# First full version of a two-layer graph attention kernel: hand-synchronised engine programs, with fast and general paths chosen at run time

A Trainium2 kernel in raw Bass, reviewed for correctness before it was run.

## The reference

~~~python
import numpy as np
import jax
import jax.numpy as jnp
def _softmax(x, axis=-1):
    return jax.nn.softmax(x, axis=axis)
def _gelu(x):
    return jax.nn.gelu(x, approximate=True)
def _silu(x):
    return jax.nn.silu(x)
def _sigmoid(x):
    return jax.nn.sigmoid(x)
def _layernorm(x, axis=-1, eps=1e-05):
    m = jnp.mean(x, axis=axis, keepdims=True)
    v = jnp.var(x, axis=axis, keepdims=True)
    return (x - m) / jnp.sqrt(v + eps)
def _scatter_add(tgt, idx, src, axis=0):
    return tgt.at[idx].add(src)
def _segment_sum(src, seg, n):
    return jax.ops.segment_sum(src, seg, n)
kernel_name = 'mk_adj_preln_d2_adj_r2_26a72e'
def setup_inputs(seed: int=0):
    np.random.seed(seed)
    _w = jnp.asarray
    def _rec_inputs():
        import jax
        import jax.numpy as jnp
        _gk = jax.random.key(seed)
        x = -0.000929 + 1 * jax.random.normal(jax.random.fold_in(_gk, 1), (8192, 128), jnp.float32)
        _a = jax.random.bernoulli(jax.random.fold_in(_gk, 2), 0.00195312, (8192, 8192))
        _a = jnp.logical_or(_a, jnp.swapaxes(_a, -1, -2))
        _a = jnp.logical_or(_a, jnp.eye(8192, dtype=bool))
        adj = _a.astype(jnp.int32)
        return (x, adj)
    x, adj = _rec_inputs()
    def _L0_gnn_setup():
        import jax, jax.numpy as jnp
        import numpy as np
        N = 4096
        IN = 128
        OUT = 128
        THR = 0.0001
        ALPHA = 0.2
        NEG = -1000000000.0
        key = jax.random.key(seed)
        k1, k2, k3, k4 = jax.random.split(key, 4)
        inp = jax.random.normal(k1, (N, IN), jnp.float32)
        W = jax.random.normal(k2, (IN, OUT), jnp.float32) * (1.414 * np.sqrt(2.0 / (IN + OUT)))
        a = jax.random.normal(k3, (2 * OUT, 1), jnp.float32) * (1.414 * np.sqrt(2.0 / (2 * OUT + 1)))
        adj = jax.random.randint(k4, (N, N), 0, 2, jnp.int32)
        return {'input': inp, 'W': W, 'a': a, 'adj': adj, 'M': N}
    _L0_gnn_all = _L0_gnn_setup()
    _L0_gnn_in = {k: v for k, v in _L0_gnn_all.items() if k in ('W', 'a')}
    del _L0_gnn_all
    def _L1_gnn_setup():
        import jax, jax.numpy as jnp
        import numpy as np
        ALPHA = 0.2
        NEG_INF = -9000000000000000.0
        key = jax.random.key(seed)
        k1, k2, k3, k4 = jax.random.split(key, 4)
        N, F_IN, F_OUT = (4096, 128, 128)
        h = jax.random.normal(k1, (N, F_IN), dtype=jnp.float32)
        adj = jax.random.randint(k2, (N, N), 0, 2, dtype=jnp.int32)
        W = jax.random.normal(k3, (F_IN, F_OUT), dtype=jnp.float32) * (1.414 / np.sqrt(F_IN))
        a = jax.random.normal(k4, (2 * F_OUT, 1), dtype=jnp.float32) * (1.414 / np.sqrt(2 * F_OUT))
        return {'h': h, 'adj': adj, 'W': W, 'a': a}
    _L1_gnn_all = _L1_gnn_setup()
    _L1_gnn_in = {k: v for k, v in _L1_gnn_all.items() if k in ('W', 'a')}
    del _L1_gnn_all
    return {'x': x, 'adj': adj, 'L0_gnn_W': _L0_gnn_in['W'], 'L0_gnn_a': _L0_gnn_in['a'], 'L1_gnn_W': _L1_gnn_in['W'], 'L1_gnn_a': _L1_gnn_in['a']}
def reference(x, adj, L0_gnn_W, L0_gnn_a, L1_gnn_W, L1_gnn_a):
    import jax
    import jax.numpy as jnp
    def _L0_gnn_ref(input, W, a, adj, M):
        import jax, jax.numpy as jnp
        import numpy as np
        N = 4096
        IN = 128
        OUT = 128
        THR = 0.0001
        ALPHA = 0.2
        NEG = -1000000000.0
        h = input @ W
        a_src = a[:OUT, 0]
        a_dst = a[OUT:, 0]
        e = jax.nn.leaky_relu((h[:M] @ a_src)[:, None] + (h @ a_dst)[None, :], negative_slope=ALPHA)
        valid = (adj[:M] > 0) & (h.sum(axis=1) != 0)[None, :]
        att = jax.nn.softmax(jnp.where(valid, e, NEG), axis=1)
        att = jnp.where(valid, att, 0.0)
        L = valid.sum(axis=1).astype(h.dtype)
        top = att.max(axis=1)
        attention = jnp.where(att >= THR, att, 0.0) * L[:, None]
        attention = jnp.where((top > THR)[:, None], attention, 0.0)
        h_prime = attention @ h
        return jax.nn.elu(h[:M] + h_prime)
    def _L1_gnn_ref(h, adj, W, a):
        import jax, jax.numpy as jnp
        import numpy as np
        ALPHA = 0.2
        NEG_INF = -9000000000000000.0
        Wh = h @ W
        F_out = W.shape[1]
        e_src = Wh @ a[:F_out, 0]
        e_dst = Wh @ a[F_out:, 0]
        e = jax.nn.leaky_relu(e_src[:, None] + e_dst[None, :], negative_slope=ALPHA)
        attention = jax.nn.softmax(jnp.where(adj > 0, e, NEG_INF), axis=1)
        h_prime = attention @ Wh
        return h_prime
    h = jnp.maximum(_layernorm(x, axis=-1), 0.0)
    x = x + _L0_gnn_ref(h, L0_gnn_W, L0_gnn_a, adj, 8192)
    h = jnp.maximum(_layernorm(x, axis=-1), 0.0)
    x = x + _L1_gnn_ref(h, adj, L1_gnn_W, L1_gnn_a)
    return x
_drawn_inputs = setup_inputs
def setup_inputs(seed=0):
    import zlib
    import numpy as np
    out = dict(_drawn_inputs(seed))
    spreads = {}
    factors = {'L1_gnn_a': 8.0}
    for name, (base, spread) in spreads.items():
        noise = np.random.default_rng([zlib.crc32(name.encode()), seed]).standard_normal(out[name].shape)
        drawn = base * np.exp(spread * noise) if base else spread * noise
        out[name] = jnp.asarray(drawn.astype(out[name].dtype))
    for name, factor in factors.items():
        out[name] = (out[name] * factor).astype(out[name].dtype)
    return out
~~~

## The kernel

A first version; none has passed the check yet.

The kernel computes two pre-normalised graph attention layers over 8192 nodes in raw engine blocks with hand-written semaphores. For each layer, `prepare` does the layernorm, the projection and the scores, and a flag read at run time picks one of two `attend` bodies. The fast body replaces the per-edge exponential by row functions, `max(row2 * r, d_row)` in layer 0 and a folded max/min form in layer 1. The general body probes a row maximum and exponentiates each chunk. Each body is a software pipeline of four lead steps, a hardware loop of ten trips with six steps each, and three tail steps.

~~~python
from contextlib import ExitStack
import concourse.bass as bass
from concourse import mybir
ALU = mybir.AluOpType
ACT = mybir.ActivationFunctionType
AX = mybir.AxisListType
F32 = mybir.dt.float32
I32 = mybir.dt.int32
N = 8192
F = 128
P = 128
T = N // P
FZ = F + 1
ALPHA = 0.2
THR = 1e-4
EPS = 1e-5
CH = 2048
NC = N // CH
SLOTS = 2
ADJS = 3
ACCS = 3
UJ = 8
U = T // UJ
UC = U // NC
Q = 16
QT = T // Q
QN = QT * P
UN = 6
LEAD = 4
LOOPS = (T - LEAD) // UN
DVE_UNITS = [[], [1, 5]]
FAST_SPREAD = 85.0
SHIFT = 30.0
MARGIN = 0.01
SMALL = 1e-30
NEVER = 1e30
def kernel_program(nc, x, adj, W0, a0, W1, a1, out):
    ctx = ExitStack()
    def sb(name, shape, dt=F32):
        return ctx.enter_context(nc.sbuf_tensor(name, shape, dt))
    def ps(name, cols):
        return ctx.enter_context(nc.psum_tensor(name, [P, cols], F32))
    sems = {}
    def sem(name):
        if name not in sems:
            sems[name] = ctx.enter_context(nc.semaphore(name))
        return sems[name]
    with ctx:
        d_row = sb("d_row", [P, N])
        row2 = sb("row2", [P, N])
        h_all = sb("h_all", [P, T, FZ])
        weights = [sb(f"weights{i}", [P, N]) for i in range(SLOTS)]
        adj_buf = [sb(f"adj_buf{i}", [P, CH], I32) for i in range(ADJS)]
        wT = [sb(f"wT{i}", [P, UJ * P]) for i in range(2)]
        ident = sb("ident", [P, P])
        ones = sb("ones", [P, P])
        minus_half = sb("minus_half", [P, 1])
        W_sb = sb("W_sb", [P, F])
        a_two = sb("a_two", [P, 2])
        a_dst_cols = sb("a_dst_cols", [P, P])
        mean_row = sb("mean_row", [P, F])
        h_sums = sb("h_sums", [P, Q])
        h_mean = sb("h_mean", [P, 1])
        sd_col = sb("sd_col", [P, T, 2])
        D_col = sb("D_col", [P, T])
        r_col = sb("r_col", [P, T])
        lin = sb("lin", [P, T])
        d_max = sb("d_max", [P, Q])
        d_min = sb("d_min", [P, Q])
        inv_any = sb("inv_any", [P, Q])
        top = sb("top", [P, 1])
        low = sb("low", [P, 1])
        base = sb("base", [P, 1])
        exp_bias = sb("exp_bias", [P, 3])
        flag = sb("flag", [P, 3])
        flag_i = sb("flag_i", [P, 1], I32)
        z_part = sb("z_part", [P, SLOTS, NC])
        cnt_part = sb("cnt_part", [P, SLOTS, NC])
        v_part = sb("v_part", [P, NC])
        v_top = sb("v_top", [P, 4])
        neg_m = sb("neg_m", [P, SLOTS])
        z_sum = sb("z_sum", [P, UN])
        n_edges = sb("n_edges", [P, UN])
        theta = sb("theta", [P, UN])
        scale = sb("scale", [P, UN])
        empty = sb("empty", [P, UN])
        x_res = sb("x_res", [P, ACCS, F])
        h_res = sb("h_res", [P, ACCS, F])
        y = sb("y", [P, F])
        y_exp = sb("y_exp", [P, F])
        x_out = sb("x_out", [P, ACCS, F])
        turn = [ps(f"turn{i}", UJ * P) for i in range(2)]
        acc = [ps(f"acc{i}", 512) for i in range(ACCS)]
        spare = ps("spare", 512)
        x_mid = nc.dram_tensor("x_mid", [N, F], F32, kind="Internal").ap()
        h_mid = nc.dram_tensor("h_mid", [N, F], F32, kind="Internal").ap()
        def constants():
            made = sem("constants_made")
            with nc.Block() as block:
                @block.gpsimd
                def _(pool):
                    nc.gpsimd.memset(ident[:], 0.0).then_inc(made, 1)
                    pool.wait_ge(made, 1)
                    nc.gpsimd.affine_select(out=ident[:], in_=ident[:], compare_op=ALU.not_equal, fill=1.0,
                                            base=0, pattern=[[-1, P]], channel_multiplier=1).then_inc(made, 1)
                @block.vector
                def _(dve):
                    nc.vector.memset(ones[:], 1.0)
                    nc.vector.memset(minus_half[:], -0.5)
        def prepare(layer, x_in, W_in, a_in):
            first = layer == 0
            x_all = weights[0][:].rearrange("p (t f) -> p t f", f=F)
            hn = weights[1][:].rearrange("p (t f) -> p t f", f=F)
            mean_diag = row2[:, 0:F]
            hnT = [row2[:, (1 + i) * QN:(2 + i) * QN] for i in range(2)]
            hT = [row2[:, (3 + i) * QN:(4 + i) * QN] for i in range(2)]
            inv = row2[:, 5 * QN:6 * QN]
            st = row2[:, 6 * QN:6 * QN + 6 * T].rearrange("p (t k) -> p t k", k=6)
            r0 = 8 * QN
            mean, var, rstd, tmp, tmp2 = [row2[:, r0 + i * T:r0 + (i + 1) * T] for i in range(5)]
            x_view = x_in.rearrange("(t p) f -> p t f", p=P)
            h_view = h_mid.rearrange("(t p) f -> p t f", p=P)
            h_stored = sem(f"p{layer}_h_stored")
            hn_ps = [turn[0][:, i * QN:(i + 1) * QN] for i in range(2)]
            h_ps = [turn[1][:, i * QN:(i + 1) * QN] for i in range(2)]
            hT_ps, d_ps, sum_ps, s_ps = acc[0], acc[1], acc[2], spare
            n = f"p{layer}_"
            x_loaded = [sem(n + f"x_loaded{i}") for i in range(4)]
            w_loaded = sem(n + "w_loaded")
            chain = sem(n + "vector_chain")
            a_cols = sem(n + "a_cols_ready")
            var_ready = sem(n + "var_ready")
            std_ready = sem(n + "std_ready")
            hn_ready = sem(n + "hn_ready")
            hn_turned = sem(n + "hn_turned")
            hnT_ready = sem(n + "hnT_ready")
            hT_done = sem(n + "hT_done")
            hT_ready = sem(n + "hT_ready")
            h_done = sem(n + "h_done")
            d_done = sem(n + "d_done")
            h_kept = sem(n + "h_kept")
            d_kept = sem(n + "d_kept")
            diag_ready = sem(n + "diag_ready")
            mean_done = sem(n + "mean_done")
            with nc.Block() as block:
                @block.sync
                def _(sp):
                    for i in range(4):
                        c = slice(i * T // 4, (i + 1) * T // 4)
                        sp.dma_start(x_all[:, c, :], x_view[:, c, :]).then_inc(x_loaded[i], 16)
                    sp.dma_start(W_sb[:], W_in).then_inc(w_loaded, 16)
                    sp.dma_start(a_two[:, 0:1], a_in[0:F, :]).then_inc(w_loaded, 16)
                    sp.dma_start(a_two[:, 1:2], a_in[F:2 * F, :]).then_inc(w_loaded, 16)
                    if first:
                        for q in range(Q):
                            sp.wait_ge(h_kept, q + 1)
                            sp.dma_start(h_view[:, q * QT:(q + 1) * QT, :], h_all[:, q * QT:(q + 1) * QT, 0:F])\
                                .then_inc(h_stored, 16)
                        sp.wait_ge(h_stored, 16 * Q)
                @block.vector
                def _(dve):
                    links = [0]
                    def link(ins):
                        links[0] += 1
                        ins.then_inc(chain, 1)
                        dve.wait_ge(chain, links[0])
                    for i in range(4):
                        dve.wait_ge(x_loaded[i], 16)
                        for t in range(i * T // 4, (i + 1) * T // 4):
                            last = nc.vector.bn_stats(st[:, t, :], x_all[:, t, :])
                    link(last)
                    link(nc.vector.tensor_tensor(mean, st[:, :, 1], st[:, :, 4], ALU.add))
                    link(nc.vector.tensor_scalar(mean, mean, 0.5, None, ALU.mult))
                    link(nc.vector.tensor_tensor(tmp, st[:, :, 1], st[:, :, 4], ALU.subtract))
                    link(nc.vector.tensor_tensor(tmp, tmp, tmp, ALU.mult))
                    link(nc.vector.tensor_tensor(var, st[:, :, 2], st[:, :, 5], ALU.add))
                    link(nc.vector.scalar_tensor_tensor(var, tmp, F / 4.0, var, ALU.mult, ALU.add))
                    nc.vector.tensor_scalar(var, var, 1.0 / F, EPS, ALU.mult, ALU.add).then_inc(var_ready, 1)
                    dve.wait_ge(std_ready, 1)
                    link(nc.vector.reciprocal(rstd, tmp2))
                    link(nc.vector.tensor_tensor(tmp, rstd, rstd, ALU.mult))
                    link(nc.vector.tensor_tensor(tmp, tmp, var, ALU.mult))
                    link(nc.vector.tensor_scalar(tmp, tmp, -0.5, 1.5, ALU.mult, ALU.add))
                    link(nc.vector.tensor_tensor(rstd, rstd, tmp, ALU.mult))
                    for t in range(T):
                        ins = nc.vector.tensor_scalar(hn[:, t, :], x_all[:, t, :], mean[:, t:t + 1], rstd[:, t:t + 1],
                                                      ALU.subtract, ALU.mult)
                        if t % QT == QT - 1:
                            ins.then_inc(hn_ready, 1)
                        if t == QT - 1:
                            dve.wait_ge(w_loaded, 48)
                            nc.vector.tensor_scalar(a_dst_cols[:], ones[:], a_two[:, 1:2], None, ALU.mult)\
                                .then_inc(a_cols, 1)
                    for q in range(Q):
                        cols = slice(q * QN, (q + 1) * QN)
                        dve.wait_ge(h_done, q + 1)
                        nc.vector.tensor_copy(h_all[:, q * QT:(q + 1) * QT, 0:F],
                                              h_ps[q % 2].rearrange("p (t f) -> p t f", f=F)).then_inc(h_kept, 1)
                        dve.wait_ge(d_done, q + 1)
                        nc.vector.tensor_reduce(d_max[:, q:q + 1], d_ps[:, 0:QN], AX.X, ALU.max)
                        nc.vector.tensor_reduce(d_min[:, q:q + 1], d_ps[:, 0:QN], AX.X, ALU.min)
                        if first:
                            link(nc.vector.tensor_scalar(inv, sum_ps[:, 0:QN], 0.0, None, ALU.is_equal, ALU.max,
                                                         accum_out=inv_any[:, q:q + 1]))
                            nc.vector.scalar_tensor_tensor(d_row[:, cols], inv, -NEVER, d_ps[:, 0:QN],
                                                           ALU.mult, ALU.add).then_inc(d_kept, 1)
                        else:
                            nc.vector.tensor_copy(d_row[:, cols], d_ps[:, 0:QN]).then_inc(d_kept, 1)
                    link(nc.vector.tensor_copy(sd_col[:], s_ps[:, 0:2 * T].rearrange("p (t k) -> p t k", k=2)))
                    link(nc.vector.tensor_reduce(top[:], d_max[:], AX.X, ALU.max))
                    link(nc.vector.tensor_reduce(low[:], d_min[:], AX.X, ALU.min))
                    link(nc.vector.tensor_scalar(base[:], low[:], -1.0, None, ALU.add))
                    link(nc.vector.tensor_scalar(exp_bias[:, 0:1], top[:], -1.0, SHIFT, ALU.mult, ALU.add))
                    link(nc.vector.tensor_scalar(exp_bias[:, 1:2], top[:], -ALPHA, SHIFT, ALU.mult, ALU.add))
                    link(nc.vector.tensor_scalar(exp_bias[:, 2:3], top[:], ALPHA - 1.0, None, ALU.mult))
                    link(nc.vector.tensor_scalar(lin[:], sd_col[:, :, 0], top[:, 0:1], 0.0, ALU.add, ALU.max))
                    link(nc.vector.tensor_tensor(flag[:, 0:1], top[:], low[:], ALU.subtract))
                    link(nc.vector.tensor_scalar(flag[:, 2:3], flag[:, 0:1], FAST_SPREAD, None, ALU.is_gt))
                    if first:
                        link(nc.vector.tensor_reduce(flag[:, 1:2], inv_any[:], AX.X, ALU.max))
                        link(nc.vector.tensor_tensor(flag[:, 2:3], flag[:, 2:3], flag[:, 1:2], ALU.max))
                    link(nc.vector.tensor_copy(flag_i[:], flag[:, 2:3]))
                    if not first:
                        dve.wait_ge(hT_ready, Q)
                        link(nc.vector.tensor_reduce(h_mean[:], h_sums[:], AX.X, ALU.add))
                        nc.vector.tensor_scalar(mean_diag, ident[:], h_mean[:, 0:1], 1.0 / N, ALU.mult, ALU.mult)\
                            .then_inc(diag_ready, 1)
                        dve.wait_ge(mean_done, 1)
                        nc.vector.tensor_copy(mean_row[:], hT_ps[:, 0:F])
                @block.scalar
                def _(act):
                    act.wait_ge(var_ready, 1)
                    nc.scalar.activation(tmp2, var, ACT.Sqrt).then_inc(std_ready, 1)
                    for q in range(Q):
                        act.wait_ge(hn_turned, q + 1)
                        if q >= 2:
                            act.wait_ge(h_done, q - 1)
                        nc.scalar.activation(hnT[q % 2], hn_ps[q % 2], ACT.Relu).then_inc(hnT_ready, 1)
                        act.wait_ge(hT_done, q + 1)
                        if q >= 2:
                            act.wait_ge(d_done, q - 1)
                        nc.scalar.activation(hT[q % 2], hT_ps[:, 0:QN], ACT.Identity,
                                             accum_out=h_sums[:, q:q + 1]).then_inc(hT_ready, 1)
                @block.tensor
                def _(pe):
                    def turn_hn(q):
                        pe.wait_ge(hn_ready, q + 1)
                        if q >= 2:
                            pe.wait_ge(hnT_ready, q - 1)
                        for i in range(QT):
                            last = nc.tensor.transpose(hn_ps[q % 2][:, i * P:(i + 1) * P], hn[:, q * QT + i, :], ident[:])
                        last.then_inc(hn_turned, 1)
                    def products(q):
                        pe.wait_ge(hnT_ready, q + 1)
                        if q >= 1:
                            pe.wait_ge(hT_ready, q)
                        nc.tensor.matmul(hT_ps[:, 0:QN], W_sb[:], hnT[q % 2], start=True, stop=True).then_inc(hT_done, 1)
                        if q >= 2:
                            pe.wait_ge(h_kept, q - 1)
                        for i in range(QT):
                            last = nc.tensor.matmul(h_ps[q % 2][:, i * F:(i + 1) * F], hnT[q % 2][:, i * P:(i + 1) * P],
                                                    W_sb[:], start=True, stop=True)
                        last.then_inc(h_done, 1)
                    def scores(q):
                        pe.wait_ge(hT_ready, q + 1)
                        if q >= 1:
                            pe.wait_ge(d_kept, q)
                        if q == 0:
                            pe.wait_ge(a_cols, 1)
                        nc.tensor.matmul(d_ps[:, 0:QN], a_dst_cols[:], hT[q % 2], start=True, stop=True)
                        if first:
                            nc.tensor.matmul(sum_ps[:, 0:QN], ones[:], hT[q % 2], start=True, stop=True)
                        for i in range(QT):
                            t = q * QT + i
                            last = nc.tensor.matmul(s_ps[:, 2 * t:2 * t + 2], hT[q % 2][:, i * P:(i + 1) * P], a_two[:],
                                                    start=True, stop=True)
                        last.then_inc(d_done, 1)
                    turn_hn(0)
                    pe.wait_ge(w_loaded, 48)
                    for q in range(Q):
                        if q + 1 < Q:
                            turn_hn(q + 1)
                        products(q)
                        if q >= 1:
                            scores(q - 1)
                    scores(Q - 1)
                    if not first:
                        pe.wait_ge(diag_ready, 1)
                        nc.tensor.matmul(hT_ps[:, 0:F], ones[:], mean_diag, start=True, stop=True)\
                            .then_inc(mean_done, 1)
        def attend(layer, general, x_in, x_to):
            first = layer == 0
            n = f"a{layer}_"
            folded = not first and not general
            LK = 2 * NC if general else NC
            COLS = FZ if folded else F
            adj_loaded = [sem(n + f"adj_loaded{i}") for i in range(ADJS)]
            row_link = sem(n + "row_link")
            row_done = sem(n + "row_functions_done")
            adj_used = sem(n + "adj_used")
            adj_counted = sem(n + "adj_counted")
            probe_link = sem(n + "probe_link")
            probed = sem(n + "chunk_probed")
            m_ready = sem(n + "m_ready")
            lrelu_link = sem(n + "lrelu_link")
            lrelu_done = sem(n + "lrelu_done")
            e_ready = sem(n + "e_ready")
            formed = sem(n + "factored_formed")
            thresholded = sem(n + "thresholded")
            turned = sem(n + "unit_turned")
            by_act = sem(n + "wT_by_act")
            by_dve = sem(n + "wT_by_dve")
            summed = sem(n + "unit_summed")
            acc_read = sem(n + "acc_read")
            y_exp_ready = sem(n + "y_exp_ready")
            rest_link = sem(n + "rest_link")
            rest_ready = sem(n + "rest_ready")
            res_loaded = [sem(n + f"res_loaded{i}") for i in range(ACCS)]
            out_ready = sem(n + "out_ready")
            stored = [sem(n + f"stored{i}") for i in range(ACCS)]
            tile_link = sem(n + "tile_link")
            finish_link = sem(n + "finish_link")
            TILE_LINKS = 7
            FINISH_LINKS = 4
            RES = 32 if first else 16
            dve_units = [] if general else DVE_UNITS[layer]
            act_units = [u for u in range(U) if u not in dve_units]
            x_view = x_in.rearrange("(t p) f -> t p f", p=P)
            h_view = h_mid.rearrange("(t p) f -> t p f", p=P)
            out_view = x_to.rearrange("(t p) f -> t p f", p=P)
            adj_view = adj.rearrange("(t p) (c n) -> t p c n", p=P, n=CH)
            def chunk(c):
                return slice(c * CH, (c + 1) * CH)
            def steps(eng, step):
                for st in range(LEAD):
                    step(0, st)
                with eng.Fori(0, LOOPS) as it:
                    for r in range(UN):
                        step(it, LEAD + r)
                for st in range(LEAD + LOOPS * UN, T + 3):
                    step(0, st)
            def wait(eng, sm, it, per_step, value):
                if value > 0:
                    eng.wait_ge(sm, it * (UN * per_step) + value)
            def runs(st, lag):
                return 0 <= st - lag < T
            def wait_adj(eng, it, st, i):
                no = st * LK + i
                eng.wait_ge(adj_loaded[no % ADJS], it * (UN * LK // ADJS * 16) + (no // ADJS + 1) * 16)
            def wait_slot(eng, it, st, c):
                wait(eng, turned, it, U, (st - SLOTS) * U + (c + 1) * UC if st >= SLOTS else 0)
            def wait_moved(eng, it, st, u):
                if u < 0:
                    st, u = st - 1, u + U
                if u in dve_units:
                    wait(eng, by_dve, it, len(dve_units),
                         (st - 1) * len(dve_units) + dve_units.index(u) + 1 if st >= 1 else 0)
                else:
                    wait(eng, by_act, it, len(act_units),
                         (st - 1) * len(act_units) + act_units.index(u) + 1 if st >= 1 else 0)
            with nc.Block() as block:
                @block.sync
                def _(sp):
                    def step(it, st):
                        for i in range(LK):
                            if runs(st, 0):
                                no = st * LK + i
                                wait(sp, adj_used, it, LK, no - ADJS + 1)
                                if first and not general:
                                    wait(sp, adj_counted, it, LK, no - ADJS + 1)
                                sp.dma_start(adj_buf[no % ADJS][:], adj_view[it * UN + st, :, i % NC, :])\
                                    .then_inc(adj_loaded[no % ADJS], 16)
                            if i == 2 and runs(st, 3):
                                b = (st - 3) % ACCS
                                wait(sp, out_ready, it, 1, st - 2)
                                sp.dma_start(out_view[it * UN + (st - 3)], x_out[:, b]).then_inc(stored[b], 16)
                            if i == 3 and runs(st, 1):
                                b = (st - 1) % ACCS
                                wait(sp, out_ready, it, 1, st - ACCS)
                                sp.dma_start(x_res[:, b], x_view[it * UN + (st - 1)]).then_inc(res_loaded[b], 16)
                                if first:
                                    sp.dma_start(h_res[:, b], h_view[it * UN + (st - 1)]).then_inc(res_loaded[b], 16)
                    steps(sp, step)
                    for b in range(ACCS):
                        sp.wait_ge(stored[b], 16 * len(range(b, T, ACCS)))
                @block.gpsimd
                def _(pool):
                    def step(it, st):
                        if not (first and runs(st, 2)):
                            return
                        b = (st - 2) % ACCS
                        wait(pool, y_exp_ready, it, 1, st - 1)
                        nc.gpsimd.tensor_scalar(y_exp[:], y_exp[:], 1.0, -1.0, ALU.min, ALU.add).then_inc(rest_link, 1)
                        wait(pool, rest_link, it, 1, st - 1)
                        nc.gpsimd.tensor_tensor(x_res[:, b], y_exp[:], x_res[:, b], ALU.add).then_inc(rest_ready, 1)
                    steps(pool, step)
                @block.scalar
                def _(act):
                    def move_unit(it, st, u):
                        if runs(st, 1) and u in act_units:
                            wait(act, turned, it, U, (st - 1) * U + u + 1)
                            wait(act, summed, it, U, (st - 1) * U + u - 1)
                            nc.scalar.activation(wT[u % 2][:], turn[u % 2][:], ACT.Relu if folded else ACT.Identity)\
                                .then_inc(by_act, 1)
                    def count(it, st, c):
                        wait_adj(act, it, st, c)
                        wait_slot(act, it, st, c)
                        if c == 0:
                            wait(act, m_ready, it, 1, st - SLOTS + 1)
                        no = st * LK + c
                        nc.scalar.activation(weights[st % SLOTS][:, chunk(c)], adj_buf[no % ADJS][:], ACT.Sign,
                                             bias=minus_half[:, 0:1], accum_out=cnt_part[:, st % SLOTS, c:c + 1])\
                            .then_inc(adj_counted, 1)
                    def step(it, st):
                        for c in range(NC):
                            if first and not general and runs(st, 0):
                                count(it, st, c)
                            for u in range(c * UC, (c + 1) * UC):
                                move_unit(it, st, u)
                            if first and c == 1 and runs(st, 2):
                                wait(act, acc_read, it, 1, st - 1)
                                wait(act, rest_link, it, 1, st - 2)
                                nc.scalar.activation(y_exp[:], y[:], ACT.Exp).then_inc(y_exp_ready, 1)
                        if general and runs(st, 0):
                            wait(act, m_ready, it, 1, st + 1)
                            for c in range(NC):
                                w = weights[st % SLOTS][:, chunk(c)]
                                wait(act, lrelu_done, it, NC, st * NC + c + 1)
                                nc.scalar.activation(w, w, ACT.Exp, bias=neg_m[:, st % SLOTS:st % SLOTS + 1])\
                                    .then_inc(e_ready, 1)
                    if not general:
                        row = weights[0] if first else row2
                        nc.scalar.activation(r_col[:], lin[:], ACT.Exp, scale=ALPHA - 1.0)
                        if first:
                            nc.scalar.activation(row2[:], d_row[:], ACT.Exp, scale=ALPHA, bias=exp_bias[:, 1:2])\
                                .then_inc(row_link, 1)
                            act.wait_ge(row_link, 1)
                            nc.scalar.activation(d_row[:], d_row[:], ACT.Exp, bias=exp_bias[:, 0:1])\
                                .then_inc(row_done, 1)
                        else:
                            nc.scalar.activation(D_col[:], sd_col[:, :, 1], ACT.Exp, scale=ALPHA,
                                                 bias=exp_bias[:, 1:2]).then_inc(row_link, 1)
                            nc.scalar.activation(d_row[:], d_row[:], ACT.Exp, scale=1.0 - ALPHA,
                                                 bias=exp_bias[:, 2:3]).then_inc(row_done, 1)
                    steps(act, step)
                @block.tensor
                def _(pe):
                    def turn_unit(it, st, u):
                        if u % UC == 0:
                            c = u // UC
                            if first:
                                wait(pe, thresholded, it, NC, (st - 1) * NC + c + 1)
                            else:
                                wait(pe, adj_used, it, LK, (st - 1) * LK + LK - NC + c + 1)
                        wait_moved(pe, it, st, u - 2)
                        for b in range(UJ):
                            j = (u * UJ + b) * P
                            last = nc.tensor.transpose(turn[u % 2][:, b * P:(b + 1) * P],
                                                       weights[(st - 1) % SLOTS][:, j:j + P], ident[:])
                        last.then_inc(turned, 1)
                    def sum_unit(it, st, u):
                        wait_moved(pe, it, st, u)
                        if u == 0:
                            wait(pe, acc_read, it, 1, st - ACCS)
                        for b in range(UJ):
                            j = u * UJ + b
                            last = nc.tensor.matmul(acc[(st - 1) % ACCS][:, 0:COLS], wT[u % 2][:, b * P:(b + 1) * P],
                                                    h_all[:, j, 0:COLS], start=(j == 0), stop=(j == T - 1))
                        last.then_inc(summed, 1)
                    def step(it, st):
                        if runs(st, 1):
                            for u in range(U + 1):
                                if u < U:
                                    turn_unit(it, st, u)
                                if u >= 1:
                                    sum_unit(it, st, u - 1)
                    if folded:
                        pe.wait_ge(row_link, 3)
                    steps(pe, step)
                @block.vector
                def _(dve):
                    def link(ins, sm, it, per_step, value):
                        ins.then_inc(sm, 1)
                        wait(dve, sm, it, per_step, value)
                    def tlink(ins, it, st, i):
                        link(ins, tile_link, it, TILE_LINKS, st * TILE_LINKS + i)
                    def flink(ins, it, st, i):
                        link(ins, finish_link, it, FINISH_LINKS, (st - 2) * FINISH_LINKS + i)
                    def move_unit(it, st, u):
                        if runs(st, 1) and u in dve_units:
                            wait(dve, turned, it, U, (st - 1) * U + u + 1)
                            wait(dve, summed, it, U, (st - 1) * U + u - 1)
                            if folded:
                                nc.vector.tensor_scalar(wT[u % 2][:], turn[u % 2][:], 0.0, None, ALU.max)\
                                    .then_inc(by_dve, 1)
                            else:
                                nc.vector.tensor_copy(wT[u % 2][:], turn[u % 2][:]).then_inc(by_dve, 1)
                    def row_scalar(cols, it, st):
                        return cols[:, bass.ds(it * UN + st, 1)]
                    def probe(it, st, c):
                        w = weights[st % SLOTS][:, chunk(c)]
                        wait_adj(dve, it, st, c)
                        wait_slot(dve, it, st, c)
                        nc.vector.scalar_tensor_tensor(w, adj_buf[(st * LK + c) % ADJS][:], 0.0, row2[:, chunk(c)],
                                                       ALU.is_gt, ALU.mult).then_inc(adj_used, 1)
                        wait(dve, adj_used, it, LK, st * LK + c + 1)
                        nc.vector.tensor_reduce(v_part[:, c:c + 1], w, AX.X, ALU.max).then_inc(probe_link, 1)
                        wait(dve, probe_link, it, NC, st * NC + c + 1)
                        nc.vector.tensor_scalar(w, w, 0.0, None, ALU.is_gt, ALU.add,
                                                accum_out=cnt_part[:, st % SLOTS, c:c + 1]).then_inc(probed, 1)
                    def shift(it, st):
                        wait(dve, probed, it, NC, (st + 1) * NC)
                        tlink(nc.vector.tensor_reduce(v_top[:, 0:1], v_part[:], AX.X, ALU.max), it, st, 1)
                        tlink(nc.vector.tensor_scalar(v_top[:, 1:2], v_top[:, 0:1], base[:, 0:1], None, ALU.add),
                              it, st, 2)
                        tlink(nc.vector.tensor_tensor(v_top[:, 2:3], v_top[:, 1:2],
                                                      sd_col[:, bass.ds(it * UN + st, 1), 0], ALU.add), it, st, 3)
                        tlink(nc.vector.scalar_tensor_tensor(v_top[:, 3:4], v_top[:, 2:3], ALPHA, v_top[:, 2:3],
                                                             ALU.mult, ALU.max), it, st, 4)
                        nc.vector.tensor_scalar(neg_m[:, st % SLOTS:st % SLOTS + 1], v_top[:, 3:4], -1.0, -MARGIN,
                                                ALU.mult, ALU.add).then_inc(m_ready, 1)
                    def lrelu(it, st, c):
                        w = weights[st % SLOTS][:, chunk(c)]
                        nc.vector.tensor_scalar(w, d_row[:, chunk(c)], sd_col[:, bass.ds(it * UN + st, 1), 0], None,
                                                ALU.add).then_inc(lrelu_link, 1)
                        wait(dve, lrelu_link, it, NC, st * NC + c + 1)
                        nc.vector.scalar_tensor_tensor(w, w, ALPHA, w, ALU.mult, ALU.max).then_inc(lrelu_done, 1)
                    def mask_general(it, st, c):
                        w = weights[st % SLOTS][:, chunk(c)]
                        wait_adj(dve, it, st, NC + c)
                        wait(dve, e_ready, it, NC, st * NC + c + 1)
                        nc.vector.scalar_tensor_tensor(w, adj_buf[(st * LK + NC + c) % ADJS][:], 0.0, w, ALU.max, ALU.min,
                                                       accum_out=z_part[:, st % SLOTS, c:c + 1]).then_inc(adj_used, 1)
                    def form(it, st, c):
                        w = weights[st % SLOTS][:, chunk(c)]
                        wait_slot(dve, it, st, c)
                        wait(dve, adj_counted, it, NC, st * NC + c + 1)
                        nc.vector.scalar_tensor_tensor(w, row2[:, chunk(c)], row_scalar(r_col, it, st),
                                                       d_row[:, chunk(c)], ALU.mult, ALU.max).then_inc(formed, 1)
                    def mask(it, st, c):
                        w = weights[st % SLOTS][:, chunk(c)]
                        wait(dve, formed, it, NC, st * NC + c + 1)
                        nc.vector.scalar_tensor_tensor(w, adj_buf[(st * LK + c) % ADJS][:], 0.0, w, ALU.is_gt, ALU.mult,
                                                       accum_out=z_part[:, st % SLOTS, c:c + 1]).then_inc(adj_used, 1)
                    def form_masked(it, st, c):
                        wait_adj(dve, it, st, c)
                        wait_slot(dve, it, st, c)
                        nc.vector.scalar_tensor_tensor(weights[st % SLOTS][:, chunk(c)], d_row[:, chunk(c)],
                                                       row_scalar(r_col, it, st), adj_buf[(st * LK + c) % ADJS][:],
                                                       ALU.max, ALU.min).then_inc(adj_used, 1)
                    def row_sums(it, st):
                        b = slice(st % UN, st % UN + 1)
                        wait(dve, adj_used, it, LK, (st + 1) * LK)
                        if first:
                            tlink(nc.vector.tensor_reduce(n_edges[:, b], cnt_part[:, st % SLOTS, :], AX.X, ALU.add),
                                  it, st, 5)
                            if not general:
                                nc.vector.tensor_scalar(n_edges[:, b], n_edges[:, b], 0.5, N / 2.0, ALU.mult, ALU.add)\
                                    .then_inc(m_ready, 1)
                        ins = nc.vector.tensor_reduce(z_sum[:, b], z_part[:, st % SLOTS, :], AX.X, ALU.add)
                        if first:
                            tlink(ins, it, st, 6)
                            tlink(nc.vector.tensor_scalar(theta[:, b], z_sum[:, b], THR, None, ALU.mult), it, st, 7)
                        else:
                            ins.then_inc(tile_link, 3)
                            wait(dve, tile_link, it, TILE_LINKS, (st + 1) * TILE_LINKS)
                    def threshold(it, st, c):
                        w = weights[st % SLOTS][:, chunk(c)]
                        nc.vector.scalar_tensor_tensor(w, w, theta[:, st % UN:st % UN + 1], w, ALU.is_ge, ALU.mult)\
                            .then_inc(thresholded, 1)
                    def finish(it, st):
                        g = st - 2
                        a = acc[g % ACCS]
                        b = slice(g % UN, g % UN + 1)
                        z = a[:, F:FZ] if folded else z_sum[:, b]
                        wait(dve, summed, it, U, (g + 1) * U)
                        flink(nc.vector.tensor_scalar(scale[:, b], z, SMALL, None, ALU.max), it, st, 1)
                        flink(nc.vector.reciprocal(scale[:, b], scale[:, b]), it, st, 2)
                        no = g // ACCS
                        wait(dve, res_loaded[g % ACCS], it, 0, 0)
                        dve.wait_ge(res_loaded[g % ACCS], it * (UN // ACCS * RES) + (no + 1) * RES)
                        if first:
                            flink(nc.vector.tensor_tensor(scale[:, b], scale[:, b], n_edges[:, b], ALU.mult), it, st, 3)
                            wait(dve, y_exp_ready, it, 1, g)
                            nc.vector.scalar_tensor_tensor(y[:], a[:, 0:F], scale[:, b], h_res[:, g % ACCS],
                                                           ALU.mult, ALU.add).then_inc(acc_read, 1)
                            return
                        if no >= 1:
                            dve.wait_ge(stored[g % ACCS], it * (UN // ACCS * 16) + no * 16)
                        flink(nc.vector.tensor_scalar(empty[:, b], z, 0.0, None, ALU.is_le), it, st, 3)
                        nc.vector.scalar_tensor_tensor(x_out[:, g % ACCS], a[:, 0:F], scale[:, b], x_res[:, g % ACCS],
                                                       ALU.mult, ALU.add).then_inc(acc_read, 1)
                        wait(dve, acc_read, it, 1, g + 1)
                        nc.vector.scalar_tensor_tensor(x_out[:, g % ACCS], mean_row[:], empty[:, b], x_out[:, g % ACCS],
                                                       ALU.mult, ALU.add).then_inc(out_ready, 1)
                    def finish_elu(it, st):
                        g = st - 2
                        wait(dve, rest_ready, it, 1, g + 1)
                        if g >= ACCS:
                            dve.wait_ge(stored[g % ACCS], it * (UN // ACCS * 16) + g // ACCS * 16)
                        nc.vector.scalar_tensor_tensor(x_out[:, g % ACCS], y[:], 0.0, x_res[:, g % ACCS],
                                                       ALU.max, ALU.add).then_inc(out_ready, 1)
                    def step(it, st):
                        makes, finishes = runs(st, 0), runs(st, 2)
                        if general:
                            if makes:
                                for c in range(NC):
                                    probe(it, st, c)
                                shift(it, st)
                                for c in range(NC):
                                    lrelu(it, st, c)
                                for c in range(NC):
                                    mask_general(it, st, c)
                                row_sums(it, st)
                                if first:
                                    for c in range(NC):
                                        threshold(it, st, c)
                            if finishes:
                                finish(it, st)
                                if first:
                                    finish_elu(it, st)
                            return
                        if makes and first:
                            form(it, st, 0)
                        for c in range(NC):
                            if makes and first:
                                if c + 1 < NC:
                                    form(it, st, c + 1)
                                mask(it, st, c)
                            elif makes:
                                form_masked(it, st, c)
                            for u in range(c * UC, (c + 1) * UC):
                                move_unit(it, st, u)
                            if c == 0 and finishes:
                                finish(it, st)
                        if makes and first:
                            row_sums(it, st)
                            for c in range(NC):
                                threshold(it, st, c)
                        if first and finishes:
                            finish_elu(it, st)
                    if general:
                        nc.vector.tensor_scalar(row2[:], d_row[:], base[:, 0:1], 0.0, ALU.subtract, ALU.max)\
                            .then_inc(row_link, 1)
                        dve.wait_ge(row_link, 1)
                    elif first:
                        dve.wait_ge(row_done, 1)
                    else:
                        dve.wait_ge(row_link, 1)
                        D = D_col[:].rearrange("p (t o) -> p t o", o=1)
                        nc.vector.tensor_tensor(h_all[:, :, 0:F], h_all[:, :, 0:F], D.to_broadcast([P, T, F]), ALU.mult)\
                            .then_inc(row_link, 1)
                        nc.vector.tensor_copy(h_all[:, :, F:FZ], D).then_inc(row_link, 1)
                        dve.wait_ge(row_done, 1)
                    steps(dve, step)
        constants()
        for layer, x_in, W_in, a_in, x_to in ((0, x, W0, a0, x_mid), (1, x_mid, W1, a1, out)):
            prepare(layer, x_in, W_in, a_in)
            wide = nc.values_load(flag_i[0:1, 0:1], min_val=0, max_val=1)
            with nc.If(wide > 0):
                attend(layer, True, x_in, x_to)
            with nc.Else():
                attend(layer, False, x_in, x_to)
_INS = ['x', 'adj', 'L0_gnn_W', 'L0_gnn_a', 'L1_gnn_W', 'L1_gnn_a']
_OUTS = [((8192, 128), 'float32')]
def kernel(**inputs):
    import numpy as _np
    import concourse.bacc as _bacc
    from concourse import mybir as _mybir
    from concourse.bass_utils import run_bass_kernel_spmd as _run
    nc = _bacc.Bacc("TRN2", target_bir_lowering=False, num_devices=1)
    arrays, args = {}, []
    for name in _INS:
        a = _np.ascontiguousarray(inputs[name])
        arrays[f"in_{name}_dram"] = a
        args.append(nc.dram_tensor(f"in_{name}_dram", a.shape, _mybir.dt.from_np(a.dtype), kind="ExternalInput").ap())
    for i, (shape, dtype) in enumerate(_OUTS):
        dt = _mybir.dt.from_np(_np.dtype(dtype))
        args.append(nc.dram_tensor(f"out_{i}_dram", shape, dt, kind="ExternalOutput").ap())
    kernel_program(nc, *args)
    r = _run(nc, [arrays], core_ids=[0])
    got = tuple(r.results[0][f"out_{i}_dram"] for i in range(len(_OUTS)))
    return got[0]
~~~

## The check

The check is the build for the chip, then a run in the instruction-level simulator with its race detector on. The run must end, and the outputs must be finite and agree with the reference within bounds. The ways it can end:

A. it passes
B. a data race: two accesses to the same memory (SBUF, PSUM or DRAM) that nothing orders, a PSUM bank conflict among them
C. a semaphore race: a wait that different increments can meet, or an increment or clear that is not ordered with a wait and can change what the wait sees
D. deadlock or hang: instructions wait on each other for ever, whether the build finds the cycle, the simulator stops, or the run times out
E. NaN or inf turns up in an output or on the way
F. wrong values: finite, but they differ from the reference by more than the check allows
G. a read of memory that was never written or still holds another tile's data, or an access out of bounds
H. the build refuses the kernel: no space, an operand or instruction that the hardware rules do not allow, or a check of the builder such as low-precision accumulation
I. the chip stops the program with an error

## The review, before the run

**Path taken.** Layer 0 scores have a standard deviation near 1.2, so their spread is about 10. Layer 1, with `a` scaled by 8, spreads to about 50. Both are under `FAST_SPREAD = 85.0`, and an exactly zero `h` sum is very unlikely. `wide` is therefore 0 and both layers run `attend(layer, False, ...)`.

**Least trusted: `tile_link` in layer 0's fast path.** `tlink` waits for `st * TILE_LINKS + i` with `TILE_LINKS = 7`, whichever path runs.
- General path, layer 0: `shift` gives links 1 to 4 and `row_sums` gives 5, 6 and 7, which makes seven per step.
- General path, layer 1: four from `shift`, then `then_inc(tile_link, 3)`, again seven.
- Fast path, layer 1: `row_sums` is never called.
- Fast path, layer 0: `step` calls `row_sums` but never `shift`. The first link is `tlink(nc.vector.tensor_reduce(n_edges[:, b], ...), it, st, 5)`.

At step 0 that last case raises `tile_link` from 0 to 1, then VectorE waits for 0*7+5 = 5. Only VectorE increments this semaphore, and its next increment lies behind the wait. Nothing supplies the missing four.

**What the other engines do then.**
- VectorE never reaches `threshold`, so `thresholded` stays 0.
- TensorE blocks in `turn_unit` of step 1.
- ScalarE finishes the four counts of step 0 and one of step 1, then waits for `turned`.
- SP issues adjacency loads 0 to 6 and blocks on `adj_used >= 5` for load 7.
- Pool waits for `y_exp_ready`.

No engine can move.

**Could something fail earlier?**
- Space: the large buffers take 196,864 bytes per partition and the small ones about 10,000, or 202 KiB. The Trainium skill's SBUF page gives about 208 KiB usable. PSUM uses 4 + 3 + 1 = 8 banks.
- Layernorm: the `bn_stats` merge uses `F / 4.0` = 64*64/128, which is correct. Every dependent VectorE step waits on `chain`.
- `hn_ps` and `h_ps` are one bank per half. `turn_hn` waits `hnT_ready` at q-1 and `products` waits `h_kept` at q-1, so the previous user has been read.
- `hnT` and `hT` reuse is held by `h_done` and `d_done` at q-1. `d_ps` and `sum_ps` are held by `d_kept`.
- `s_ps` takes many `start=True` matmuls into distinct columns of one bank. Clearing written-bits leaves the data, and the only read follows the last `d_done`.
- The order of `turn_hn`, `products` and `scores` on TensorE has no cycle with ScalarE or VectorE.
- DMA counts: `w_loaded` is waited at its full 48 and `h_stored` at 256. Each `x_loaded[i]` has one transfer.
- Row functions: `row2` is read from `d_row` before the in-place exponential, held by `row_link`. VectorE waits on `row_done`, which also follows `r_col`.
- Step 0: `form` waits `adj_counted`, so ScalarE's Sign output is finished before VectorE overwrites that chunk. `mask` inherits the load order through the same wait. SP waits on both `adj_used` and `adj_counted` before reusing a buffer.
- Every address read before the stall has been written.

**Loop arithmetic.** 4 + 10*6 = 64 steps, then three tail steps. Six is divisible by `SLOTS` and `ACCS`, and 24 adjacency chunks per trip by `ADJS`. At st = 4 all loop wait values passed to `wait` are positive except the 0 of `wait(dve, res_loaded[g % ACCS], it, 0, 0)` in `finish`, so only that one is dropped by `if value > 0`. `finish_link` is used only up to 3 of `FINISH_LINKS = 4` in both layers: the `flink` values are (st-2)*4+i with three increments per step. At g = 1 the wait for 5 would find only 4, so a second stall of the same kind waits behind the first.

**Not reached.** ELU takes `Exp` of unclamped `y`, and with about 33 edges per row some values may overflow before the `min`. Dynamic scalar pointers and the If/Else builder calls carry some build risk.

Chances: A 1%, B 2%, C 1%, D 91%, E 1%, F 1%, G 1%, H 2%, I 0%.
Forecast: D.

## The result

The version deadlocked.

~~~text
DeadlockException: Deadlock detected!
simulate(): machine quiescent with 60 timeline(s) still parked — deadlock:
  core 0 I-4864: parked on SemWait { wait: SyncWait { sync_type: semaphore, id: 127, ant_name: Some("a0_adj_used"), wait_mode: sem_ge_imm, wait_value: Some(5), wait_reg: None }, receive_overhead_ns: 0 }
  core 0 I-5220: parked on SemWait { wait: SyncWait { sync_type: semaphore, id: 142, ant_name: Some("a0_y_exp_ready"), wait_mode: sem_ge_imm, wait_value: Some(1), wait_reg: None }, receive_overhead_ns: 35 }
  core 0 I-5222: parked on DeviceAcquire { device: Engine { engine: Pool, component: WAIT_STAGE }, role: OTHER, parts: DeviceParts { mask: 65535, mode: 0 } }
  core 0 I-5224: parked on DeviceAcquire { device: Engine { engine: Pool, component: WAIT_STAGE }, role: OTHER, parts: DeviceParts { mask: 65535, mode: 0 } }
  core 0 I-5226: parked on DeviceAcquire { device: Engine { engine: Pool, component: WAIT_STAGE }, role: OTHER, parts: DeviceParts { mask: 65535, mode: 0 } }
  core 0 I-5228: parked on DeviceAcquire { device: Engine { engine: Pool, component: WAIT_STAGE }, role: OTHER, parts: DeviceParts { mask: 65535, mode: 0 } }
  core 0 I-5297: parked on SemWait { wait: SyncWait { sync_type: semaphore, id: 137, ant_name: Some("a0_unit_turned"), wait_mode: sem_ge_imm, wait_value: Some(1), wait_reg: None }, receive_overhead_ns: 8 }
  core 0 I-5299: parked on DeviceAcquire { device: Engine { engine: Activation, component: WAIT_STAGE }, role: OTHER, parts: DeviceParts { mask: 65535, mode: 0 } }
  core 0 I-5301: parked on DeviceAcquire { device: Engine { engine: Activation, component: WAIT_STAGE }, role: OTHER, parts: DeviceParts { mask: 65535, mode: 0 } }
  core 0 I-5303: parked on DeviceAcquire { device: Engine { engine: Activation, component: WAIT_STAGE }, role: OTHER, parts: DeviceParts { mask: 65535, mode: 0 } }
  core 0 I-5827: parked on DeviceAcquire { device: Engine { engine: PE, component: WAIT_STAGE }, role: OTHER, parts: DeviceParts { mask: 65535, mode: 0 } }
  core 0 I-5827: parked on SemWait { wait: SyncWait { sync_type: semaphore, id: 136, ant_name: Some("a0_thresholded"), wait_mode: sem_ge_imm, wait_value: Some(1), wait_reg: None }, receive_overhead_ns: 29 }
  core 0 I-5828: parked on DeviceAcquire { device: Engine { engine: PE, component: WAIT_STAGE }, role: OTHER, parts: DeviceParts { mask: 65535, mode: 0 } }
  core 0 I-5829: parked on DeviceAcquire { device: Engine { engine: PE, component: WAIT_STAGE }, role: OTHER, parts: DeviceParts { mask: 65535, mode: 0 } }
[cut]
~~~

## The repair

A later version passed the same check. Against the failing version:

~~~diff
--- before.py
+++ after.py
@@ -88,6 +88,7 @@
         h_res = sb("h_res", [P, ACCS, F])
         y = sb("y", [P, F])
         y_exp = sb("y_exp", [P, F])
+        rest = sb("rest", [P, F])
         x_out = sb("x_out", [P, ACCS, F])
         turn = [ps(f"turn{i}", UJ * P) for i in range(2)]
         acc = [ps(f"acc{i}", 512) for i in range(ACCS)]
@@ -312,16 +313,17 @@
             by_dve = sem(n + "wT_by_dve")
             summed = sem(n + "unit_summed")
             acc_read = sem(n + "acc_read")
+            y_neg_ready = sem(n + "y_neg_ready")
             y_exp_ready = sem(n + "y_exp_ready")
             rest_link = sem(n + "rest_link")
-            rest_ready = sem(n + "rest_ready")
             res_loaded = [sem(n + f"res_loaded{i}") for i in range(ACCS)]
             out_ready = sem(n + "out_ready")
             stored = [sem(n + f"stored{i}") for i in range(ACCS)]
             tile_link = sem(n + "tile_link")
             finish_link = sem(n + "finish_link")
-            TILE_LINKS = 7
-            FINISH_LINKS = 4
+            SHIFT_LINKS = 4 if general else 0
+            TILE_LINKS = SHIFT_LINKS + (3 if first else 1)
+            FINISH_LINKS = 3
             RES = 32 if first else 16
             dve_units = [] if general else DVE_UNITS[layer]
             act_units = [u for u in range(U) if u not in dve_units]
@@ -383,17 +385,6 @@
                     steps(sp, step)
                     for b in range(ACCS):
                         sp.wait_ge(stored[b], 16 * len(range(b, T, ACCS)))
-                @block.gpsimd
-                def _(pool):
-                    def step(it, st):
-                        if not (first and runs(st, 2)):
-                            return
-                        b = (st - 2) % ACCS
-                        wait(pool, y_exp_ready, it, 1, st - 1)
-                        nc.gpsimd.tensor_scalar(y_exp[:], y_exp[:], 1.0, -1.0, ALU.min, ALU.add).then_inc(rest_link, 1)
-                        wait(pool, rest_link, it, 1, st - 1)
-                        nc.gpsimd.tensor_tensor(x_res[:, b], y_exp[:], x_res[:, b], ALU.add).then_inc(rest_ready, 1)
-                    steps(pool, step)
                 @block.scalar
                 def _(act):
                     def move_unit(it, st, u):
@@ -419,8 +410,10 @@
                                 move_unit(it, st, u)
                             if first and c == 1 and runs(st, 2):
                                 wait(act, acc_read, it, 1, st - 1)
-                                wait(act, rest_link, it, 1, st - 2)
-                                nc.scalar.activation(y_exp[:], y[:], ACT.Exp).then_inc(y_exp_ready, 1)
+                                wait(act, rest_link, it, 2, (st - 3) * 2 + 1)
+                                nc.scalar.activation(y_exp[:], y[:], ACT.Relu, scale=-1.0).then_inc(y_neg_ready, 1)
+                                wait(act, y_neg_ready, it, 1, st - 1)
+                                nc.scalar.activation(y_exp[:], y_exp[:], ACT.Exp, scale=-1.0).then_inc(y_exp_ready, 1)
                         if general and runs(st, 0):
                             wait(act, m_ready, it, 1, st + 1)
                             for c in range(NC):
@@ -553,17 +546,17 @@
                         wait(dve, adj_used, it, LK, (st + 1) * LK)
                         if first:
                             tlink(nc.vector.tensor_reduce(n_edges[:, b], cnt_part[:, st % SLOTS, :], AX.X, ALU.add),
-                                  it, st, 5)
+                                  it, st, SHIFT_LINKS + 1)
                             if not general:
                                 nc.vector.tensor_scalar(n_edges[:, b], n_edges[:, b], 0.5, N / 2.0, ALU.mult, ALU.add)\
                                     .then_inc(m_ready, 1)
                         ins = nc.vector.tensor_reduce(z_sum[:, b], z_part[:, st % SLOTS, :], AX.X, ALU.add)
                         if first:
-                            tlink(ins, it, st, 6)
-                            tlink(nc.vector.tensor_scalar(theta[:, b], z_sum[:, b], THR, None, ALU.mult), it, st, 7)
+                            tlink(ins, it, st, SHIFT_LINKS + 2)
+                            tlink(nc.vector.tensor_scalar(theta[:, b], z_sum[:, b], THR, None, ALU.mult),
+                                  it, st, SHIFT_LINKS + 3)
                         else:
-                            ins.then_inc(tile_link, 3)
-                            wait(dve, tile_link, it, TILE_LINKS, (st + 1) * TILE_LINKS)
+                            tlink(ins, it, st, SHIFT_LINKS + 1)
                     def threshold(it, st, c):
                         w = weights[st % SLOTS][:, chunk(c)]
                         nc.vector.scalar_tensor_tensor(w, w, theta[:, st % UN:st % UN + 1], w, ALU.is_ge, ALU.mult)\
@@ -595,11 +588,14 @@
                                                        ALU.mult, ALU.add).then_inc(out_ready, 1)
                     def finish_elu(it, st):
                         g = st - 2
-                        wait(dve, rest_ready, it, 1, g + 1)
+                        wait(dve, y_exp_ready, it, 1, g + 1)
+                        link(nc.vector.tensor_scalar(rest[:], y_exp[:], -1.0, None, ALU.add),
+                             rest_link, it, 2, g * 2 + 1)
                         if g >= ACCS:
                             dve.wait_ge(stored[g % ACCS], it * (UN // ACCS * 16) + g // ACCS * 16)
-                        nc.vector.scalar_tensor_tensor(x_out[:, g % ACCS], y[:], 0.0, x_res[:, g % ACCS],
-                                                       ALU.max, ALU.add).then_inc(out_ready, 1)
+                        link(nc.vector.scalar_tensor_tensor(rest[:], y[:], 0.0, rest[:], ALU.max, ALU.add),
+                             rest_link, it, 2, g * 2 + 2)
+                        nc.vector.tensor_tensor(x_out[:, g % ACCS], rest[:], x_res[:, g % ACCS], ALU.add)                            .then_inc(out_ready, 1)
                     def step(it, st):
                         makes, finishes = runs(st, 0), runs(st, 2)
                         if general:
~~~

## Which parts matter

Each of these was run through the same check:

- only the part of the repair at lines 91 to 91 (from `x_out = sb("x_out", [P, ACCS, F])`) of the failing version: deadlocked, as before
- only the part of the repair at lines 323 to 396 (from `TILE_LINKS = 7`) of the failing version: deadlocked, as before
- the repair without its part at lines 422 to 423 (from `wait(act, rest_link, it, 1, st - 2)`) of the failing version: produced NaN or inf ("NonfiniteError: dt.float32@y_set:[[128, 128], [1, 128]]_acted has 1 nonfinite elements, 0.006103515625%")
- the repair without its part at lines 556 to 556 (from `it, st, 5)`) of the failing version: deadlocked, as before

## Why

**The fault.** In `attend`, `TILE_LINKS = 7` assumes seven `tile_link` increments per step for every path. The waits are numbered to match: `shift` uses 1 to 4 and `row_sums` uses 5, 6 and 7. The non-general branch of VectorE's `step` calls `row_sums` in layer 0 but never `shift`.

**Order of events, layer 0, step 0.** VectorE forms and masks four chunks, which raises `adj_used` to 4. It enters `row_sums`, passes its wait for `adj_used` at 4, and reduces `cnt_part` with `it, st, 5)`. That raises `tile_link` from 0 to 1. The wait that follows is for 0*7 + 5 = 5. Every other increment of `tile_link` on the path taken comes later in VectorE's own program, behind this wait, so VectorE waits for itself.

**How the message follows.**
- `threshold` comes after `row_sums` on VectorE, so it never runs. TensorE, at unit 0 of step 1, is parked on `a0_thresholded` at 1.
- ScalarE's first `move_unit` of step 1 comes after TensorE's blocked transposes, so it is parked on `a0_unit_turned` at 1.
- Pool's first action is in step 2. It needs an `Exp` that comes after ScalarE's parked move, so it is parked on `a0_y_exp_ready` at 1.
- SP wants load 7 and needs 7 - 3 + 1 = 5 on `a0_adj_used`. Four were given. This fixes VectorE after the four masks and before the first mask of step 1.

VectorE's own parked line is not among those printed; the list is cut.

**What removes it.** Two groups act together:
- the constants `SHIFT_LINKS = 4 if general else 0` and `TILE_LINKS = SHIFT_LINKS + (3 if first else 1)`;
- the values `SHIFT_LINKS + 1`, `+ 2` and `+ 3` in `row_sums`.

On layer 0's fast path this gives three increments and waits for 1, 2 and 3 per step. It is a cure: every wait still follows its own producer, and only the count is corrected.

For the literals a run decides this: the full repair with only line 556 left at `5` deadlocked, since 0*3 + 5 is still 5 against 1. The block at lines 323 to 396 alone, with the old literals, deadlocked as well, but it also removes the Pool program, which supplies `rest_ready` to the old `finish_elu`, so that run could not have passed in any case. That the stride is needed too follows from the code: with 7 kept and the new literals, step 1 would wait for 7 + 1 = 8 with 4 given. No run holds the tile-link edits alone.

**A second miscount.** `FINISH_LINKS = 4` stands against three `flink` calls per step. At g = 1 VectorE would wait for 5 with 4 given. `FINISH_LINKS = 3` corrects it. No run isolates this edit.

**A separate fault behind the deadlock.** `nc.scalar.activation(y_exp[:], y[:], ACT.Exp)` takes the exponential of unclamped `y`. The repair without lines 422 to 423 passed the stall and stopped with one non-finite element: 0.006103515625% of 128*128 is one. The replacement computes `Relu` of -y, then `Exp` of its negative, so the argument never exceeds 0. That is needed to pass, but not to end this deadlock.

**No part in the deadlock.** The new `rest` buffer alone changed nothing. Dropping the Pool block, the new `finish_elu` and the layer 1 `tlink` in `row_sums` do not touch the failing count. The last is reached only on the general path. Whether the ELU had to leave Pool is not settled, since no run isolates it. Which of the `FINISH_LINKS` stall and the overflow would have come first after a tile-link fix alone was not run.

## On a chip

It would hang on a chip too: VectorE waits for a count that only its own later instructions could supply. This rests on the code and on the Trainium skill's "Debugging Trainium Hangs", which names unsatisfiable semaphore waits as a cause of kernel hangs.

## The review in hindsight

The review was right in letter and cause. The deciding step was to list the `tile_link` increments separately for each pair of layer and path, instead of trusting the constant. That showed that layer 0's fast path calls `row_sums` without `shift`: "Nothing supplies the missing four."

It then predicted where the other engines would park, and the printed lines agree: SP on `adj_used` at 5 for load 7, TensorE on `thresholded`, ScalarE on `turned`, Pool on `y_exp_ready`.

It also worked out the `FINISH_LINKS` miscount at g = 1. The repair changes that constant, though no run tests it alone.

Its remark that `Exp` of unclamped `y` may overflow before the `min` was borne out by the run without lines 422 to 423. Filing it under "Not reached" was correct for this version, because VectorE stalls in step 0, before any `finish`.

## What to carry to other kernels

When one semaphore numbers a chain of steps and several compile-time paths share that numbering, count the increments on each path and compare them with the per-step stride and with every literal wait value. A path that skips a helper whose increments the numbering counts can leave waits asking for increments that do not come. Changing the stride without every literal is not enough, as the run of the repair without line 556 shows. After finding a deadlock, keep reading the code behind it: here a second miscount and an overflowing `Exp` stood behind it, and the run without lines 422 to 423 stopped on the `Exp`.
